# A change to a kernel

A Trainium2 kernel in raw Bass. Each change is traced through the code before it is run; then its result is given, and at the end why.

## The inputs

From the reference program:

~~~python
kernel_name = 'mk_conv_preact_d4_conv_nchw64_r2_d1e8b8'
~~~

The reference program's inputs, by name, type and shape:

~~~text
x: float32 [32, 32, 32, 32]
L0_conv_Wg: float32 [32, 8]
L0_conv_bg: float32 [8]
L0_conv_Wexp: float32 [8, 32, 32, 3, 3]
L0_conv_bexp: float32 [8, 32]
L1_conv_w_route: float32 [4, 32]
L1_conv_b_route: float32 [4]
L1_conv_w_experts: float32 [4, 32, 32, 3, 3]
L2_conv_codebook: float32 [512, 32]
L3_conv_w_grid: float32 [18, 32]
L3_conv_b_grid: float32 [18]
L3_conv_w_conv: float32 [32, 32, 3, 3]
~~~

## The kernel

This version passes the check below. Parts that the changes do not touch are left out, as marked.

~~~python
from contextlib import ExitStack
import numpy as np
import concourse.bass as bass
from concourse import mybir
ALU = mybir.AluOpType
ACT = mybir.ActivationFunctionType
AX = mybir.AxisListType
# ... lines 8 to 13 stand in the diff
GROUPS = B // IMG
P = IMG * C
# ... lines 16 to 26 left out
G1 = W + 2
TAPS = 9
CODES = 512
CCH = CODES // 128
TILES = PIX // 128
CORN = 4
TROWS = 9 * 128
XP3 = TROWS + G1 + 2
ROW = TAPS * CORN * C
TC = TAPS * C
# ... lines 37 to 42 stand in the diff
def build(nc, A, out):
    ctx = ExitStack()
    with ctx:
        def sb(name, shape, dt=F32):
            return ctx.enter_context(nc.sbuf_tensor(name, shape, dt))
        def bank(name):
            return ctx.enter_context(nc.psum_tensor(name, [128, 512], F32))
        def sem(name):
            return ctx.enter_context(nc.semaphore(name))
        ident = sb("ident_sb", [128, 128])
# ... lines 53 to 59 stand in the diff
        bexp = sb("bexp_sb", [128, 2])
        wg = sb("wg_sb", [3 * C, E0])
        bg = sb("bg_sb", [PATCHES, IMG, E0])
# ... lines 63 to 72 stand in the diff
        xres = sb("xres", [128, PIX])
        xfin = sb("xfin", [128, PIX])
        xlast = sb("xlast", [128, PIX])
# ... lines 76 to 79 left out
        nr = sb("nr", [128, 4])
# ... lines 81 to 92 stand in the diff
        rt_t = sb("rt_t", [IMG * E0, PATCHES])
# ... lines 94 to 99 left out
        xp1 = sb("xp1", [128, G1 * G1])
        sm1 = sb("sm1", [128, 4, E1])
# ... lines 102 to 108 stand in the diff
        xp3 = sb("xp3", [128, XP3])
        NK = IMG * TILES * TAPS
        pos = sb("pos", [128, 2, IMG, TILES * TAPS])
# ... lines 112 to 114 left out
        idx = sb("idx_sb", [128, IMG, TILES, TAPS])
        wq = sb("wq", [128, IMG, TILES, TAPS * CORN])
        idx_slot = sb("idx_slot", [128, TILES, TAPS], U32)
# ... lines 118 to 128 stand in the diff
        loaded = sem("loaded")
        zeroed = sem("zeroed")
        sq_ready = sem("sq_ready")
        norms_ready = sem("norms_ready")
# ... lines 133 to 162 left out
        score_done = sem("score_done")
        onehot_ready = sem("onehot_ready")
# ... lines 165 to 181 stand in the diff
        conv3_done = sem("conv3_done")
        fin_ready = sem("fin_ready")
        stored = sem("stored")
# ... lines 185 to 204 stand in the diff
            for dst, src in (
                (ident[:], A["ident"]), (pick[:], A["pick_expert"]), (sume[:], A["sum_experts"]),
                (same[:], A["same_image"]), (rank[:], A["first_rank"]), (grid[:], A["grid"]),
                (w0[:], A["Wexp"]), (bexp[:], A["bexp"]), (bg[:], A["bg"].partition_broadcast(PATCHES)),
            ):
                sp.dma_start(dst, src).then_inc(loaded, 16)
            sp.wait_ge(zeroed, 1)
            for i in range(IMG):
                r = slice(C * i, C * (i + 1))
                sp.dma_start(wgrid[r, 2 * TAPS * i:2 * TAPS * (i + 1)], A["w_grid"]).then_inc(loaded, 16)
            sp.dma_start(wg[2 * C:3 * C, :], A["Wg"]).then_inc(loaded, 16)
            def load_x(g):
# ... lines 217 to 225 stand in the diff
                sp.sem_inc(sp_passed, 1)
                sp.dma_start(win_dram.rearrange("i (c n) s -> (i c) (n s)", c=C),
                             win.rearrange("p n s -> p (n s)")).then_inc(win_out, 16)
                sp.wait_ge(win_out, 16 * (g + 1))
                sp.sem_inc(sp_passed, 1)
                sp.wait_ge(tabled[IMG - 1], 16 * g)
                sp.sem_inc(sp_passed, 1)
                for i in range(IMG):
                    for dy in range(3):
                        n = CUT if dy == 2 else CUT - 1
                        sp.dma_start(xs0[C * dy:C * (dy + 1), i, :, 0:n],
                                     win_dram[i].rearrange("(p c) s -> c p s", c=C)[:, :, dy * WIN:dy * WIN + n]
                                     ).then_inc(xs0_loaded, 16)
                sp.wait_ge(yc_done, NV * (g + 1) + AHEAD)
                sp.wait_ge(y_in, 16 * g)
                for i in range(IMG):
                    sp.dma_start(y_dram[i].rearrange("(p c) s -> c p s", c=C),
                                 yc[C * i:C * (i + 1), :].rearrange("c (p s) -> c p s", s=PS * PS)
# ... lines 244 to 296 stand in the diff
                r = slice(C * i, C * (i + 1))
                act.dma_start(wmix[r], A["w_mix"]).then_inc(loaded, 16)
# ... lines 299 to 306 stand in the diff
                act.dma_start(wc[0:n, r, :], A["w_conv"][128 * r:128 * r + n, :]).then_inc(loaded, 16)
            act.wait_ge(loaded, LOADS)
# ... lines 309 to 321 stand in the diff
                    for i in range(IMG):
                        n = IMG * (NV * g + v) + i
                        for h in range(2):
                            act.wait_ge(conv0_done, 2 * n + h + 1)
                            if h == 0:
# ... lines 327 to 398 stand in the diff
                for h in range(2):
                    dve.bn_stats(stats[:, h, :], src[:, h * 512:(h + 1) * 512])
# ... lines 401 to 403 left out
                dve.tensor_scalar(ve[:], mv[:, 1:2], EPS, None, ALU.add).then_inc(var_ready, 1)
# ... lines 405 to 412 left out
                dve.drain()
# ... lines 414 to 432 stand in the diff
                dve.drain()
# ... lines 434 to 442 left out
                dve.tensor_reduce(win[:, :, WIN * WIN].rearrange("p (v h) -> p v h", h=NV),
                                  bass.AP(a.tensor, a.offset, [a.ap[0], [PS * NV, NV], [1, NV], [NV, WIN]]),
                                  AX.X, ALU.add)
# ... lines 446 to 451 stand in the diff
                dve.drain()
# ... lines 453 to 456 left out
                dve.tensor_tensor(lg[:, 1], lg[:, 0], per_image(mx[:, 0]), ALU.subtract).then_inc(diff_ready, 1)
# ... lines 458 to 469 left out
                dve.tensor_tensor(lg[:, 5], lg[:, 4], per_image(mx[:, 1]), ALU.mult).then_inc(route_ready, 1)
                dve.wait_ge(route_t, g + 1)
                dve.tensor_copy(rt_t[:], P0[0:IMG * E0, 64:64 + PATCHES]).then_inc(route_t_sb, 1)
                dve.wait_ge(route_b, g + 1)
                dve.tensor_copy(rtb[:], P1[:, 0:2 * IMG * PATCHES].rearrange("p (k n) -> p k n", n=PATCHES)
# ... lines 475 to 480 stand in the diff
                        e = ex0[:, i % 2].rearrange("p h (n s) -> p h n s", s=PS * PS)
# ... lines 482 to 495 stand in the diff
                dve.tensor_reduce(sm1[:, 0, 0:1], grid1, AX.XY, ALU.add)
                dve.drain()
                dve.tensor_scalar(sm1[:, 3, :], wroute[:], sm1[:, 0, 0:1], 1.0 / PIX, ALU.mult, ALU.mult
                                  ).then_inc(pooled, 1)
                dve.wait_ge(rlog_ready, g + 1)
                dve.tensor_tensor(sm1[:, 1, :], P0[:, 0:E1], broute[:], ALU.add).then_inc(z_ready, 1)
                dve.wait_ge(ez_ready, g + 1)
                dve.tensor_scalar(sm1[:, 2, :], sm1[:, 2, :], 1.0, None, ALU.add)
                dve.drain()
                dve.reciprocal(sm1[:, 0, :], sm1[:, 2, :])
                dve.drain()
                dve.tensor_scalar(mix[:], wmix[:, 0, :], sm1[:, 0, 0:1], None, ALU.mult)
                for e in range(1, E1):
                    dve.drain()
                    dve.scalar_tensor_tensor(out=mix[:], in0=wmix[:, e, :], scalar=sm1[:, 0, e:e + 1], in1=mix[:],
                                             op0=ALU.mult, op1=ALU.add)
                dve.drain()
# ... lines 513 to 548 stand in the diff
                ht = TILES // 2
                for h in range(2):
                    for a in range(2):
                        src = PP[h][:, 0:ht * IMG * 2 * TAPS].rearrange(
# ... lines 553 to 560 stand in the diff
                                      grid[:, a:a + 1, :].broadcast_to([128, IMG, TILES * TAPS]), ALU.add)
# ... lines 562 to 588 left out
                for q in range(CORN):
                    wy = (far if q // 2 else over)[:, 1]
                    wx = (far if q % 2 else over)[:, 0]
                    dve.tensor_tensor(wq[:].rearrange("p i t (k q) -> p (i t k) q", q=CORN)[:, :, q], wx, wy, ALU.mult)
                dve.drain()
# ... lines 594 to 646 stand in the diff
                    m = pe.matmul(P0[0:PATCHES, E0 * i:E0 * (i + 1)], xs0[2 * C:3 * C, i, :, CUT - 1],
# ... lines 648 to 650 left out
                pe.sem_inc(pe_passed, 1)
                pe.transpose(P0[0:IMG * E0, 64:64 + PATCHES], lg[:, 5].rearrange("p i e -> p (i e)"),
                             ident[0:PATCHES, 0:PATCHES]).then_inc(route_t, 1)
                pe.wait_ge(route_t_sb, g + 1)
                pe.wait_ge(cells_sb, 3 * IMG * g)
# ... lines 656 to 659 left out
                pe.sem_inc(pe_passed, 1)
                def conv(v, i):
                    n = IMG * (NV * g + v) + i
                    pe.wait_ge(relu_done, 2 * (n - 1) + AHEAD)
# ... lines 664 to 670 left out
                def add_up(v, i):
                    n = IMG * (NV * g + v) + i
                    pe.wait_ge(gated, n + 1)
                    if i == 0:
                        pe.wait_ge(yc_done, NV * g + v + AHEAD)
# ... lines 676 to 679 left out
                with pe.Fori(0, NV) as v:
                    for i in range(IMG):
# ... lines 682 to 689 stand in the diff
                grid1 = xp1[:].rearrange("p (h w) -> p h w", w=G1)
                for h in range(2):
                    for k in range(TAPS):
# ... lines 693 to 747 stand in the diff
                    n = IMG * 2 * TAPS
# ... lines 749 to 778 stand in the diff
    pick = np.zeros((IMG * E0, 2 * IMG, 128), f)
# ... lines 780 to 791 left out
    return {
# ... lines 793 to 796 left out
        "code_iota": np.tile(np.arange(CODES, dtype=f), (128, 1)),
# ... lines 798 to 828 left out
~~~

## The check

Each version is built for the chip and then run in the instruction-level simulator with its race detector on. The run must end, and the outputs must be finite and agree with the reference within bounds. A version can fail by a data race, a semaphore race, a deadlock, NaN or inf, wrong values, a read of memory that it has not written, or a refusal by the build. The simulator fills memory that was never written with NaN and refuses most reads of bytes that still belong to an earlier tile.

## Change 1, to the kernel above

~~~diff
--- before.py
+++ after.py
@@ -8,6 +8,8 @@
 F32 = mybir.dt.float32
 I32 = mybir.dt.int32
 U32 = mybir.dt.uint32
+BF16 = mybir.dt.bfloat16
+F16 = mybir.dt.float16
 B, C, H, W = 32, 32, 32, 32
 PIX = H * W
 IMG = 4
@@ -37,6 +39,7 @@
 EPS = 1e-5
 AHEAD = 3
 STORED_AHEAD = 16 * (IMG + 1)
+PARTS = 3
 INPUTS = ["x", "Wg", "bg", "Wexp", "bexp", "w_route", "b_route", "w_mix", "codebook", "codebook_t",
           "w_grid", "b_grid", "w_conv", "ident", "pick_expert", "sum_experts", "same_image",
           "code_iota", "first_rank", "grid"]
@@ -53,7 +56,7 @@
         pick = sb("pick_sb", [IMG * E0, 2 * IMG, 128])
         sume = sb("sume_sb", [128, C])
         same = sb("same_sb", [128, 128])
-        iota = sb("iota_sb", [128, CODES])
+        iota = sb("iota_sb", [128, CODES], F16)
         rank = sb("rank_sb", [PATCHES, IMG, E0])
         grid = sb("grid_sb", [128, 2, TILES * TAPS])
         w0 = sb("w0", [3 * C, 3, 2, 128])
@@ -63,10 +66,10 @@
         wmix = sb("wmix", [128, E1, TC])
         wroute = sb("wroute", [128, E1])
         broute = sb("broute", [128, E1])
-        cb2 = sb("cb2", [C + 1, CODES])
-        cbsq = sb("cbsq", [C, CODES])
+        cb2 = sb("cb2", [128, CODES])
         negone = sb("negone", [C, 1])
-        codes = sb("codes", [128, CCH, C])
+        codes = sb("codes", [128, CCH * C])
+        codes_b = sb("codes_b", [128, PARTS, CCH * C], BF16)
         wgrid = sb("wgrid", [128, IMG * 2 * TAPS])
         bgrid = sb("bgrid", [128, 2 * TAPS])
         wc = sb("wc", [128, 3, C])
@@ -81,12 +84,12 @@
         xp0 = sb("xp0", [128, G0 * G0])
         arena = sb("arena", [128, IMG * PATCHES * CUT])
         xs0 = arena[0:3 * C, :].rearrange("p (i n s) -> p i n s", i=IMG, s=CUT)
-        onehot = arena[:, 0:2 * CODES].rearrange("p (b n) -> p b n", b=2)
-        onehot_t = arena[:, 2 * CODES:4 * CODES].rearrange("p (b n) -> p b n", b=2)
-        o3 = 4 * CODES
-        xs3 = arena[:, o3:o3 + 2 * TROWS].rearrange("p (b n) -> p b n", b=2)
-        o3 += 2 * TROWS
-        cells = arena[:, o3:o3 + TROWS]
+        xs3 = arena[:, 0:2 * TROWS].rearrange("p (b n) -> p b n", b=2)
+        cells = arena[:, 2 * TROWS:3 * TROWS]
+        cbsq = arena[0:C, 0:CODES]
+        iota_f = arena[:, CODES:2 * CODES]
+        qx = arena[:, 0:PIX].rearrange("p (t c) -> p t c", c=128)
+        codes_rest = arena[:, 2 * CODES:2 * CODES + CCH * C]
         rowsum = sb("rowsum", [128, G0, NV])
         lg = sb("lg", [PATCHES, 6, IMG, E0])
         mx = sb("mx", [PATCHES, 3, IMG])
@@ -102,7 +105,10 @@
         mix = sb("mix", [128, TC])
         bd1 = sb("bd1", [128, TAPS, 128])
         xn2 = sb("xn2", [128, PIX])
-        xs2 = sb("xs2", [C + 1, 2, 128])
+        xs2 = sb("xs2", [128, IMG, 128])
+        onehot = sb("onehot", [128, 2, CODES], BF16)
+        onehot_t = sb("onehot_t", [128, 2, CODES], BF16)
+        ident_b = sb("ident_b", [128, 128], BF16)
         top = sb("top", [128, 2, 8])
         code = sb("code", [128, 2, 8], U32)
         q2 = sb("q2", [128, PIX])
@@ -118,11 +124,12 @@
         w_slot = sb("w_slot", [128, TILES, TAPS * CORN])
         ring = sb("ring", [128, TILES, ROW])
         pair = sb("pair", [128, TAPS, 2, C])
-        samp = sb("samp", [128, 2, TC])
-        samp_t = sb("samp_t", [128, 3, 256])
+        samp = sb("samp", [128, TC])
+        samp_t = sb("samp_t", [128, 3, 128])
         fin = sb("fin", [128, PIX])
-        P0, P1, P2, P3, P4, PT, PT2, PO = [bank(f"bank{n}") for n in range(8)]
-        PP = [P0, P1, P2, P3]
+        P0, P1, P2, P3, P4, P5, PT, PO = [bank(f"bank{n}") for n in range(8)]
+        PP = [P0, P1, P2, P3, P4]
+        SCORES = [P0, P1, P3, P5]
         win_dram = nc.dram_tensor("windows", [IMG, C * PATCHES, WROW], F32).ap()
         y_dram = nc.dram_tensor("y_patches", [IMG, C * PATCHES, PS * PS], F32).ap()
         table = [nc.dram_tensor(f"cells_{i}", [TROWS, CORN * C], F32).ap() for i in range(IMG)]
@@ -165,17 +172,18 @@
         turned = sem("turned")
         turned_sb = sem("turned_sb")
         q_done = sem("q_done")
-        q_sb = sem("q_sb")
+        qx_ready = sem("qx_ready")
+        qx_turned = sem("qx_turned")
         xn3_ready = sem("xn3_ready")
         flat3_ready = sem("flat3_ready")
         off_done = sem("off_done")
-        off_read = sem("off_read")
-        xs3_loaded = sem("xs3_loaded")
+        xs3_loaded = [sem("xs3_loaded_even"), sem("xs3_loaded_odd")]
         cells_t = sem("cells_t")
         cells_sb = sem("cells_sb")
         tabled = [sem(f"tabled{i}") for i in range(IMG)]
         granted = sem("granted")
-        gathered = [sem(f"gathered{t}") for t in range(TILES)]
+        gathered = [sem("gathered_even"), sem("gathered_odd")]
+        tile_ready = sem("tile_ready")
         samp_ready = sem("samp_ready")
         samp_turned = sem("samp_turned")
         samp_sb = sem("samp_sb")
@@ -185,20 +193,15 @@
         pe_passed, dve_passed = sem("pe_passed"), sem("dve_passed")
         pool_passed, sp_passed = sem("pool_passed"), sem("sp_passed")
         block = ctx.enter_context(nc.Block())
-        def schedule(eng, front, late, back):
-            for part in front:
-                part(0)
-            late(0)
+        def schedule(eng, front, tile, end):
+            front(0, lambda i, t: None, lambda i: None)
             with eng.Fori(0, GROUPS - 1) as g:
-                for i in range(IMG):
-                    back(g, i, stage=True)
-                    if i < IMG - 1:
-                        front[i](g + 1)
-                late(g + 1)
+                front(g + 1, lambda i, t: tile(g, i, t), lambda i: end(g, i))
             for i in range(IMG):
-                back(GROUPS - 1, i, stage=i < IMG - 1)
-        def view0(t, i, v):
-            pass
+                tile(GROUPS - 1, i, 0)
+                with eng.Fori(1, TILES) as t:
+                    tile(GROUPS - 1, i, t)
+                end(GROUPS - 1, i)
         @block.sync
         def _(sp):
             sp.sem_inc(stored, STORED_AHEAD)
@@ -217,9 +220,8 @@
                 sp.wait_ge(x3_ready, g)
                 sp.dma_start(xres[:], A["x"].rearrange("(g p) n -> g p n", p=P)[bass.ds(g, 1)]
                              .rearrange("g p n -> (g p) n")).then_inc(x_loaded, 16)
-            def front0(g):
-                if isinstance(g, int):
-                    load_x(g)
+            def front(g, tile, end):
+                load_x(g)
                 sp.wait_ge(win_ready, g + 1)
                 sp.sem_inc(sp_passed, 1)
                 sp.wait_ge(xs0_loaded, 16 * 3 * IMG * g)
@@ -244,53 +246,63 @@
                                  ).then_inc(y_out, 16)
                 sp.wait_ge(y_out, 16 * IMG * (g + 1))
                 sp.dma_start(yb[:], y_dram.rearrange("i (c n) s -> (i c) (n s)", c=C)).then_inc(y_in, 16)
-            def front1(g):
+                end(0)
+                end(1)
+                def shift(i):
+                    if i >= 2:
+                        sp.wait_ge(cells_t, IMG * g + i - 1)
+                    for q in range(CORN):
+                        f = (q // 2) * G1 + q % 2
+                        sp.dma_start(xs3[C * q:C * (q + 1), i % 2, :],
+                                     xp3[C * i:C * (i + 1), f:f + TROWS]).then_inc(xs3_loaded[i % 2], 16)
+                def write_table(i):
+                    sp.wait_ge(cells_sb, 3 * (IMG * g + i + 1))
+                    sp.sem_inc(sp_passed, 1)
+                    if not isinstance(g, int):
+                        sp.wait_ge(samp_ready, TILES * (IMG * (g - 1) + i + 1))
+                        sp.sem_inc(sp_passed, 1)
+                    sp.dma_start(table[i].rearrange("(n p) c -> p n c", p=128),
+                                 cells.rearrange("p (n c) -> p n c", c=128)).then_inc(tabled[i], 16)
+                sp.wait_ge(xn3_ready, g + 1)
+                shift(0)
+                shift(1)
+                for i in range(IMG):
+                    write_table(i)
+                    if i + 2 < IMG:
+                        shift(i + 2)
+                    if i == 0:
+                        end(2)
+                end(3)
+            def tile(g, i, t):
                 pass
-            def write_table(g, i):
-                sp.wait_ge(xn3_ready, g + 1)
-                if i >= 2:
-                    sp.wait_ge(cells_t, IMG * g + i - 1)
-                for q in range(CORN):
-                    f = (q // 2) * G1 + q % 2
-                    sp.dma_start(xs3[C * q:C * (q + 1), i % 2, :],
-                                 xp3[C * i:C * (i + 1), f:f + TROWS]).then_inc(xs3_loaded, 16)
-                sp.wait_ge(cells_sb, 3 * (IMG * g + i + 1))
-                sp.sem_inc(sp_passed, 1)
-                if isinstance(g, int):
-                    assert g == 0
-                else:
-                    sp.wait_ge(samp_ready, TILES * (IMG * (g - 1) + i + 1))
-                    sp.sem_inc(sp_passed, 1)
-                sp.dma_start(table[i].rearrange("(n p) c -> p n c", p=128),
-                             cells.rearrange("p (n c) -> p n c", c=128)).then_inc(tabled[i], 16)
-            def front2(g):
-                for i in range(IMG - 1):
-                    write_table(g, i)
-            def late(g):
-                write_table(g, IMG - 1)
-            def back(g, i, stage):
-                if i == 0 and not isinstance(g, int):
-                    load_x(g + 1)
-                sp.wait_ge(fin_ready, TILES // 2 * (IMG * g + i + 1) + AHEAD)
+            def end(g, i):
+                sp.wait_ge(fin_ready, TILES * (IMG * g + i + 1))
                 sp.wait_ge(stored, 16 * (IMG * g + i) + STORED_AHEAD)
                 rows = A["out"].rearrange("(n p) m -> n p m", p=C)
                 sp.dma_start(rows[bass.ds(IMG * g + i, 1)].rearrange("n p m -> (n p) m"),
                              fin[C * i:C * (i + 1), :]).then_inc(stored, 16)
-            schedule(sp, [front0, front1, front2], late, back)
+            schedule(sp, front, tile, end)
             sp.wait_ge(stored, 16 * B + STORED_AHEAD)
         @block.gpsimd
         def _(pool):
+            def seen(n):
+                pool.wait_ge(gathered[n % 2], 16 * TAPS * (TILES * IMG // 2 * g + n // 2 + 1))
+                pool.sem_inc(tile_ready, 1)
             with pool.Fori(0, GROUPS) as g:
                 for i in range(IMG):
                     pool.wait_ge(tabled[i], 16 * (g + 1))
                     for t in range(TILES):
-                        pool.wait_ge(granted, IMG * TILES * g + TILES * i + t + 1)
+                        n = TILES * i + t
+                        pool.wait_ge(granted, IMG * TILES * g + n + 1)
                         pool.sem_inc(pool_passed, 1)
                         for k in range(TAPS):
                             pool.indirect_dma_start(
                                 ring[:, t, CORN * C * k:CORN * C * (k + 1)], None, table[i],
                                 bass.IndirectOffsetOnAxis(ap=idx_slot[:, t, k:k + 1], axis=0),
-                            ).then_inc(gathered[t], 16)
+                            ).then_inc(gathered[t % 2], 16)
+                        if n > 0:
+                            seen(n - 1)
+                seen(IMG * TILES - 1)
         @block.scalar
         def _(act):
             for i in range(IMG):
@@ -299,8 +311,9 @@
                 act.dma_start(wroute[r], A["w_route"]).then_inc(loaded, 16)
             act.dma_start(broute[:], A["b_route"].partition_broadcast(128)).then_inc(loaded, 16)
             act.dma_start(cb2[0:C, :], A["codebook_t"]).then_inc(loaded, 16)
-            act.dma_start(codes[:], A["codebook"].rearrange("(k p) c -> p k c", p=128)).then_inc(loaded, 16)
-            act.dma_start(iota[:], A["code_iota"]).then_inc(loaded, 16)
+            act.dma_start(codes[:].rearrange("p (k c) -> p k c", c=C),
+                          A["codebook"].rearrange("(k p) c -> p k c", p=128)).then_inc(loaded, 16)
+            act.dma_start(iota_f, A["code_iota"]).then_inc(loaded, 16)
             act.dma_start(bgrid[:], A["b_grid"].partition_broadcast(128)).then_inc(loaded, 16)
             for r in range(3):
                 n = min(128, TC - 128 * r)
@@ -309,13 +322,14 @@
             act.sem_inc(relu_done, AHEAD)
             act.sem_inc(turned_sb, AHEAD)
             act.sem_inc(yc_done, AHEAD)
-            act.sem_inc(q_sb, AHEAD)
-            act.sem_inc(samp_sb, AHEAD)
             def root(g, n):
                 act.wait_ge(var_ready, 4 * g + n + 1)
                 act.activation(sd[:], ve[:], ACT.Sqrt).then_inc(sd_ready, 1)
-            def front0(g):
+            def front(g, tile, end):
+                tile(0, 0)
                 root(g, 0)
+                tile(0, 1)
+                tile(0, 2)
                 act.wait_ge(diff_ready, g + 1)
                 act.activation(lg[:, 2], lg[:, 1], ACT.Exp).then_inc(exp_ready, 1)
                 def row(v):
@@ -327,72 +341,83 @@
                                 act.wait_ge(sum0_done, n - 1 + AHEAD)
                             act.activation(ex0[:, i % 2, h, :], PP[2 * (i % 2) + h][:, 0:ROWN], ACT.Relu,
                                            bias=bexp[:, h:h + 1]).then_inc(relu_done, 1)
+                        if i == 1:
+                            tile(0, v + 3)
                     act.wait_ge(sum0_done, IMG * (NV * g + v + 1) + AHEAD)
                     act.wait_ge(win_out, 16 * (g + 1))
                     act.copy(yc[:, bass.ds(v * ROWN, ROWN)], P4[:, 0:ROWN]).then_inc(yc_done, 1)
                 with act.Fori(0, NV) as v:
                     row(v)
-            def front1(g):
+                for t in range(TILES // 2):
+                    tile(1, t)
                 root(g, 1)
                 act.wait_ge(z_ready, g + 1)
                 act.activation(sm1[:, 2, :], sm1[:, 1, :], ACT.Exp, scale=-1.0).then_inc(ez_ready, 1)
+                for t in range(TILES // 2, TILES):
+                    tile(1, t)
                 root(g, 2)
                 act.wait_ge(xn2_ready, g + 1)
                 def stage(t, i):
                     n = IMG * (TILES * g + t) + i
-                    act.wait_ge(score_done, n - 1 + AHEAD)
-                    act.copy(xs2[0:C, i % 2, :], xn2[C * i:C * (i + 1), bass.ds(128 * t, 128)]
+                    act.wait_ge(score_done, n - 3 + AHEAD)
+                    act.copy(xs2[0:C, i, :], xn2[C * i:C * (i + 1), bass.ds(128 * t, 128)]
                              ).then_inc(staged2, 1)
                 def turn(t, i):
                     n = IMG * (TILES * g + t) + i
                     act.wait_ge(turned, n + 1 + AHEAD)
                     act.wait_ge(q_done, n - 1 + AHEAD)
-                    act.copy(onehot_t[:, i % 2, :], PP[2 + i % 2][:, :]).then_inc(turned_sb, 1)
-                def out_q(t):
+                    act.copy(onehot_t[:, i % 2, :], P2[:, :]).then_inc(turned_sb, 1)
+                def codes_out(t):
                     act.wait_ge(q_done, IMG * (TILES * g + t + 1) + AHEAD)
-                    act.copy(q2[:, bass.ds(128 * t, 128)], P4[:, 0:128]).then_inc(q_sb, 1)
-                stage(0, 0)
-                stage(0, 1)
-                def body(t, last):
+                    act.copy(qx[:, bass.ds(t, 1), :].rearrange("p a c -> p (a c)"), P4[:, 0:128]).then_inc(qx_ready, 1)
+                def body(t, first, last):
                     for i in range(IMG):
-                        if i + 2 < IMG:
-                            stage(t, i + 2)
+                        if i == 0:
+                            stage(t, IMG - 1)
                         elif not last:
-                            stage(t + 1, i + 2 - IMG)
+                            stage(t + 1, i - 1)
                         turn(t, i)
-                    out_q(t)
-                with act.Fori(0, TILES - 1) as t:
-                    body(t, False)
-                body(TILES - 1, True)
-            def cells_copy(g, i):
-                n = IMG * g + i
-                for b in range(3):
-                    act.wait_ge(cells_t, n + 1)
-                    if b == 0:
-                        if i > 0:
-                            act.wait_ge(tabled[i - 1], 16 * (g + 1))
-                        else:
-                            act.wait_ge(tabled[IMG - 1], 16 * g)
-                    m = 512 if b < 2 else 128
-                    act.copy(cells[:, 512 * b:512 * b + m], PP[1 + b][:, 0:m]).then_inc(cells_sb, 1)
-            def front2(g):
+                        if i == 1:
+                            tile(2, t)
+                            if not first:
+                                codes_out(t - 1)
+                for i in range(IMG - 1):
+                    stage(0, i)
+                body(0, True, False)
+                with act.Fori(1, TILES - 1) as t:
+                    body(t, False, False)
+                body(TILES - 1, False, True)
+                codes_out(TILES - 1)
                 root(g, 3)
                 act.wait_ge(xn3_ready, g + 1)
                 act.copy(xn2[:].rearrange("p (h w) -> p h w", w=W),
                          xp3[:, 0:G1 * G1].rearrange("p (h w) -> p h w", w=G1)[:, 1:H + 1, 1:W + 1]
                          ).then_inc(flat3_ready, 1)
-                for i in range(IMG - 1):
-                    cells_copy(g, i)
-            def late(g):
-                cells_copy(g, IMG - 1)
-            def back(g, i, stage):
-                with act.Fori(0, TILES // 2) as p:
-                    n = TILES // 2 * (IMG * g + i) + p
-                    act.wait_ge(samp_turned, 2 * n + 2 + AHEAD)
-                    act.wait_ge(conv3_done, n + AHEAD)
-                    act.copy(samp_t[:, 0:2, :], PT[:, :].rearrange("p (r n) -> p r n", r=2)).then_inc(samp_sb, 1)
-                    act.copy(samp_t[0:C, 2, :], PT2[0:C, 0:256]).then_inc(samp_sb, 1)
-            schedule(act, [front0, front1, front2], late, back)
+                def cells_copy(i):
+                    for b in range(3):
+                        act.wait_ge(cells_t, IMG * g + i + 1)
+                        if b == 0:
+                            if i > 0:
+                                act.wait_ge(tabled[i - 1], 16 * (g + 1))
+                            else:
+                                act.wait_ge(tabled[IMG - 1], 16 * g)
+                        m = 512 if b < 2 else 128
+                        act.copy(cells[:, 512 * b:512 * b + m], PP[2 + b][:, 0:m]).then_inc(cells_sb, 1)
+                cells_copy(0)
+                cells_copy(1)
+                for t in range(TILES):
+                    tile(3, t)
+                    if t in (2, 5):
+                        cells_copy(2 if t == 2 else 3)
+            def tile(g, i, t):
+                n = TILES * (IMG * g + i) + t
+                act.wait_ge(samp_turned, n + 1)
+                act.wait_ge(conv3_done, n)
+                act.copy(samp_t[:, 0:2, :], PT[:, 0:256].rearrange("p (r n) -> p r n", r=2)).then_inc(samp_sb, 1)
+                act.copy(samp_t[0:C, 2, :], PT[0:C, 256:384]).then_inc(samp_sb, 1)
+            def end(g, i):
+                pass
+            schedule(act, front, tile, end)
         @block.vector
         def _(dve):
             def norm(g, n, src, dst):
@@ -414,19 +439,28 @@
                 return dve.tensor_scalar(dst, src if len(dst.shape) == 2 else src.rearrange("p (h w) -> p h w", w=W),
                                          mv[:, 0:1], nr[:, 3:4], ALU.subtract, ALU.mult)
             dve.sem_inc(onehot_ready, AHEAD)
-            dve.sem_inc(fin_ready, AHEAD)
-            for t in (wgrid, xp0, xp1, xp3, bd1):
-                dve.memset(t[:], 0.0)
+            for t in (wgrid[:], xp0[:], xp1[:], xp3[:], bd1[:], xs2[:], cb2[C:2 * C, :], cb2[2 * C:, :]):
+                dve.memset(t, 0.0)
+            dve.drain()
             dve.memset(xs2[C:C + 1, :, :], 1.0)
             dve.memset(negone[:], -1.0)
             dve.drain()
             dve.sem_inc(zeroed, 1)
             dve.wait_ge(loaded, LOADS)
-            dve.tensor_tensor(cbsq[:], cb2[0:C, :], cb2[0:C, :], ALU.mult).then_inc(sq_ready, 1)
+            dve.tensor_copy(iota[:], iota_f)
+            dve.tensor_copy(ident_b[:], ident[:])
+            for k in range(PARTS):
+                dve.tensor_copy(codes_b[:, k, :], codes[:] if k == 0 else codes_rest)
+                dve.drain()
+                if k < PARTS - 1:
+                    dve.tensor_tensor(codes_rest, codes[:] if k == 0 else codes_rest, codes_b[:, k, :], ALU.subtract)
+                    dve.drain()
+            dve.tensor_tensor(cbsq, cb2[0:C, :], cb2[0:C, :], ALU.mult).then_inc(sq_ready, 1)
             dve.wait_ge(norms_ready, 1)
             dve.tensor_copy(cb2[C:C + 1, :], P0[C:C + 1, :])
             dve.tensor_scalar(cb2[0:C, :], cb2[0:C, :], 2.0, None, ALU.mult)
-            def front0(g):
+            def front(g, tile, end):
+                tile(0, 0)
                 dve.wait_ge(x_loaded, 16 * (g + 1))
                 grid0 = xp0[:].rearrange("p (h w) -> p h w", w=G0)
                 norm(g, 0, xres[:], grid0[:, 1:H + 1, 1:W + 1])
@@ -446,6 +480,8 @@
                 dve.drain()
                 dve.tensor_scalar(win[:, :, WIN * WIN], win[:, :, WIN * WIN], 1.0 / (WIN * WIN), None, ALU.mult
                                   ).then_inc(win_ready, 1)
+                tile(0, 1)
+                tile(0, 2)
                 dve.wait_ge(logit_ready, g + 1)
                 dve.tensor_tensor(lg[:, 0], P0[0:PATCHES, 0:IMG * E0].rearrange("p (i e) -> p i e", i=IMG),
                                   bg[:], ALU.add)
@@ -475,6 +511,7 @@
                                 ).then_inc(route_ready, 1)
                 dve.drain()
                 with dve.Fori(0, NV) as v:
+                    tile(0, v + 3)
                     for i in range(IMG):
                         n = IMG * (NV * g + v) + i
                         dve.wait_ge(relu_done, 2 * (n + 1) + AHEAD)
@@ -482,14 +519,15 @@
                         r = rtb[:, 2 * i:2 * i + 2, bass.ds(NV * v, NV)].unsqueeze(3)
                         dve.tensor_tensor(e, e, r.broadcast_to([128, 2, NV, PS * PS]), ALU.mult
                                           ).then_inc(gated, 1)
+                end(0)
+                for t in range(TILES // 2):
+                    tile(1, t)
                 dve.wait_ge(y_in, 16 * (g + 1))
                 for v in range(H // PS):
                     x = xres[:, PS * W * v:PS * W * (v + 1)].rearrange("p (r h q) -> p r h q", r=PS, q=PS)
                     y = yb[:, ROWN * v:ROWN * v + PS * PS * (W // PS)].rearrange("p (h r q) -> p r h q", r=PS, q=PS)
                     dve.tensor_tensor(x, x, y, ALU.add)
                 dve.drain()
-            def front1(g):
-                dve.wait_ge(off_done, g)
                 grid1 = xp1[:].rearrange("p (h w) -> p h w", w=G1)[:, 1:H + 1, 1:W + 1]
                 norm(g, 1, xres[:], grid1)
                 dve.drain()
@@ -513,36 +551,46 @@
                 for i in range(IMG):
                     r = slice(C * i, C * (i + 1))
                     dve.tensor_copy(bd1[r, :, r], mix[r, :].rearrange("p (k o) -> p k o", o=C)).then_inc(bd_ready, 1)
+                for t in range(TILES // 2, TILES):
+                    tile(1, t)
                 for h in range(2):
                     dve.wait_ge(conv1_done, 2 * g + h + 1)
                     x = xres[:, 512 * h:512 * (h + 1)]
                     dve.tensor_tensor(x, x, PP[1 + h][:, :], ALU.add).then_inc(x2_ready, 1)
-                dve.drain()
+                end(1)
+                dve.drain()
+                dve.wait_ge(off_done, g)
                 norm(g, 2, xres[:], xn2[:]).then_inc(xn2_ready, 1)
                 def unit(t, i):
                     n = IMG * (TILES * g + t) + i
                     dve.wait_ge(score_done, n + 1 + AHEAD)
                     dve.sem_inc(dve_passed, 1)
-                    dve.max(top[:, i % 2, :], PP[i % 2][:, :])
+                    dve.max(top[:, i % 2, :], SCORES[i][:, :])
                     dve.drain()
-                    dve.max_index(code[:, i % 2, :], top[:, i % 2, :], PP[i % 2][:, :])
+                    dve.max_index(code[:, i % 2, :], top[:, i % 2, :], SCORES[i][:, :])
                     dve.drain()
                     dve.wait_ge(turned, n - 1 + AHEAD)
                     dve.tensor_scalar(onehot[:, i % 2, :], iota[:], code[:, i % 2, 0:1], None, ALU.is_equal
                                       ).then_inc(onehot_ready, 1)
-                with dve.Fori(0, TILES) as t:
+                def units(t):
+                    tile(2, t)
                     for i in range(IMG):
                         unit(t, i)
-            def front2(g):
-                dve.wait_ge(q_sb, TILES * (g + 1) + AHEAD)
-                dve.tensor_tensor(q2[:], q2[:], xn2[:], ALU.subtract)
+                units(0)
+                with dve.Fori(1, TILES) as t:
+                    units(t)
+                end(2)
+                for h in range(2):
+                    c = slice(512 * h, 512 * (h + 1))
+                    dve.wait_ge(qx_turned, 2 * g + h + 1)
+                    dve.tensor_tensor(q2[:, c], PP[h][:, :], xn2[:, c], ALU.subtract)
                 dve.tensor_copy(xlast[P - C:P, :], xfin[P - C:P, :]) if not isinstance(g, int) else None
                 dve.drain()
                 dve.tensor_tensor(q2[:], q2[:], xn2[:], ALU.add)
                 dve.drain()
                 dve.tensor_tensor(xfin[:], xres[:], q2[:], ALU.add).then_inc(x3_ready, 1)
                 dve.drain()
-                dve.wait_ge(xs3_loaded, 16 * CORN * IMG * g)
+                dve.wait_ge(xs3_loaded[1], 16 * CORN * IMG // 2 * g)
                 norm(g, 3, xfin[:], xp3[:, 0:G1 * G1].rearrange("p (h w) -> p h w", w=G1)[:, 1:H + 1, 1:W + 1]
                      ).then_inc(xn3_ready, 1)
                 dve.wait_ge(off_done, g + 1)
@@ -553,8 +601,7 @@
                             "p (t i k a) -> p a i t k", t=ht, i=IMG, a=2)[:, a]
                         dst = pos[:, a].rearrange("p i (t k) -> p i t k", k=TAPS)[:, :, ht * h:ht * (h + 1), :]
                         b = bgrid[:].rearrange("p (k a) -> p a k", a=2)[:, a].unsqueeze(1).unsqueeze(1)
-                        dve.tensor_tensor(dst, src, b.broadcast_to([128, IMG, ht, TAPS]), ALU.add
-                                          ).then_inc(off_read, 1)
+                        dve.tensor_tensor(dst, src, b.broadcast_to([128, IMG, ht, TAPS]), ALU.add)
                 dve.drain()
                 for a in range(2):
                     dve.tensor_tensor(pos[:, a], pos[:, a],
@@ -594,53 +641,53 @@
                 if isinstance(g, int):
                     for t in range(TILES):
                         stage_slot(0, t)
+                for t in range(TILES):
+                    tile(3, t)
+                end(3)
             def stage_slot(i, t):
-                dve.tensor_copy(w_slot[:, t, :], wq[:, i, t, :])
-                dve.tensor_scalar(idx_slot[:, t, :], idx[:, i, t, :], float(G1 + 1), None, ALU.add
-                                  ).then_inc(granted, 1)
-            def late(g):
-                pass
-            def back(g, i, stage):
-                def residual(p):
-                    n = TILES // 2 * (IMG * g + i) + p
-                    dve.wait_ge(conv3_done, n + 1 + AHEAD)
-                    if p == 0:
-                        dve.wait_ge(stored, 16 * (IMG * (g - 1) + i + 1) + STORED_AHEAD)
-                    src = xlast if i == IMG - 1 and not (isinstance(g, int)) else xfin
-                    r = slice(C * i, C * (i + 1))
-                    c = slice(256 * p, 256 * (p + 1))
-                    dve.tensor_tensor(fin[r, c], src[r, c], PO[r, 0:256], ALU.add).then_inc(fin_ready, 1)
-                for t in range(TILES):
-                    n = TILES * (IMG * g + i) + t
-                    dve.wait_ge(gathered[t], 16 * TAPS * (IMG * g + i + 1))
-                    s = ring[:, t, :].rearrange("p (n c) -> p n c", c=C)
-                    w = w_slot[:, t, :].unsqueeze(2).broadcast_to([128, TAPS * CORN, C])
-                    dve.tensor_tensor(s, s, w, ALU.mult)
-                    dve.drain()
-                    s = ring[:, t, :].rearrange("p (k y n) -> p k y n", k=TAPS, y=2)
-                    dve.tensor_tensor(pair[:].rearrange("p k x c -> p k (x c)"), s[:, :, 0], s[:, :, 1], ALU.add)
-                    dve.drain()
-                    if stage:
-                        stage_slot((i + 1) % IMG, t)
-                    dve.wait_ge(samp_turned, n - 1 + AHEAD)
-                    dve.tensor_tensor(samp[:, t % 2, :].rearrange("p (k c) -> p k c", c=C), pair[:, :, 0], pair[:, :, 1],
-                                      ALU.add).then_inc(samp_ready, 1)
-                    dve.drain()
-                    if t % 2 and t > 1:
-                        residual(t // 2 - 1)
-                residual(TILES // 2 - 1)
-            schedule(dve, [front0, front1, front2], late, back)
+                dve.tensor_copy(w_slot[:, bass.ds(t, 1), :], wq[:, i, bass.ds(t, 1), :])
+                dve.tensor_scalar(idx_slot[:, bass.ds(t, 1), :], idx[:, i, bass.ds(t, 1), :], float(G1 + 1), None,
+                                  ALU.add).then_inc(granted, 1)
+            def residual(g, i, t):
+                dve.wait_ge(conv3_done, TILES * (IMG * g + i) + t + 1)
+                src = xlast if i == IMG - 1 and not isinstance(g, int) else xfin
+                r = slice(C * i, C * (i + 1))
+                dve.tensor_tensor(fin[r, bass.ds(128 * t, 128)], src[r, bass.ds(128 * t, 128)], PO[r, 0:128],
+                                  ALU.add).then_inc(fin_ready, 1)
+            def tile(g, i, t):
+                first = isinstance(t, int) and t == 0
+                n = TILES * (IMG * g + i) + t
+                dve.wait_ge(tile_ready, n + 1)
+                s = ring[:, bass.ds(t, 1), :].rearrange("p a (n c) -> p (a n) c", c=C)
+                w = w_slot[:, bass.ds(t, 1), :].rearrange("p a n -> p (a n)").unsqueeze(2)
+                dve.tensor_tensor(s, s, w.broadcast_to([128, TAPS * CORN, C]), ALU.mult)
+                dve.drain()
+                s = ring[:, bass.ds(t, 1), :].rearrange("p a (k y n) -> p (a k) y n", k=TAPS, y=2)
+                dve.tensor_tensor(pair[:].rearrange("p k x c -> p k (x c)"), s[:, :, 0], s[:, :, 1], ALU.add)
+                dve.drain()
+                if not (isinstance(g, int) and i == IMG - 1):
+                    stage_slot((i + 1) % IMG, t)
+                dve.wait_ge(samp_turned, n)
+                dve.tensor_tensor(samp[:].rearrange("p (k c) -> p k c", c=C), pair[:, :, 0], pair[:, :, 1],
+                                  ALU.add).then_inc(samp_ready, 1)
+                if first:
+                    dve.wait_ge(stored, 16 * (IMG * (g - 1) + i + 1) + STORED_AHEAD)
+                else:
+                    residual(g, i, t - 1)
+            def end(g, i):
+                residual(g, i, TILES - 1)
+            schedule(dve, front, tile, end)
         @block.tensor
         def _(pe):
             pe.sem_inc(sum0_done, AHEAD)
             pe.sem_inc(score_done, AHEAD)
             pe.sem_inc(q_done, AHEAD)
             pe.sem_inc(turned, AHEAD)
-            pe.sem_inc(samp_turned, AHEAD)
-            pe.sem_inc(conv3_done, AHEAD)
             pe.wait_ge(sq_ready, 1)
-            pe.matmul(P0[C:C + 1, :], negone[:], cbsq[:], start=True, stop=True).then_inc(norms_ready, 1)
-            def front0(g):
+            pe.matmul(P0[C:C + 1, :], negone[:], cbsq, start=True, stop=True).then_inc(norms_ready, 1)
+            def front(g, tile, end):
+                for t in range(3):
+                    tile(0, t)
                 pe.wait_ge(xs0_loaded, 16 * 3 * IMG * (g + 1))
                 pe.sem_inc(pe_passed, 1)
                 for i in range(IMG):
@@ -682,8 +729,12 @@
                         conv(v, i)
                         if i:
                             add_up(v, i - 1)
+                        if i == 1:
+                            tile(0, v + 3)
                     add_up(v, IMG - 1)
-            def front1(g):
+                end(0)
+                for t in range(TILES // 2):
+                    tile(1, t)
                 pe.wait_ge(pooled, g + 1)
                 pe.matmul(P0[:, 0:E1], same[:], sm1[:, 3, :], start=True, stop=True).then_inc(rlog_ready, 1)
                 pe.wait_ge(bd_ready, IMG * (g + 1))
@@ -693,55 +744,59 @@
                         y = H // 2 * h + k // 3
                         m = pe.matmul(PP[1 + h][:, :], bd1[:, k, :], grid1[:, y:y + H // 2, k % 3:k % 3 + W],
                                       start=(k == 0), stop=(k == TAPS - 1))
+                        if k == TAPS // 2:
+                            tile(1, TILES // 2 + 2 * h)
                     m.then_inc(conv1_done, 1)
+                    tile(1, TILES // 2 + 2 * h + 1)
+                end(1)
                 pe.wait_ge(x2_ready, 2 * (g + 1))
                 def scores(t, i):
                     n = IMG * (TILES * g + t) + i
                     pe.wait_ge(staged2, n + 1)
-                    pe.wait_ge(onehot_ready, n - 1 + AHEAD)
-                    pe.matmul(PP[i % 2][:, :], xs2[:, i % 2, :], cb2[:], start=True, stop=True).then_inc(score_done, 1)
+                    pe.wait_ge(onehot_ready, n - 3 + AHEAD)
+                    pe.matmul(SCORES[i][:, :], xs2[:, i, :], cb2[:], start=True, stop=True).then_inc(score_done, 1)
                 def turn(t, i):
                     n = IMG * (TILES * g + t) + i
                     pe.wait_ge(onehot_ready, n + 1 + AHEAD)
-                    pe.wait_ge(turned_sb, n - 1 + AHEAD)
+                    pe.wait_ge(turned_sb, n + AHEAD)
                     for c in range(CCH):
-                        m = pe.transpose(PP[2 + i % 2][:, 128 * c:128 * (c + 1)],
-                                         onehot[:, i % 2, 128 * c:128 * (c + 1)], ident[:])
+                        m = pe.matmul(P2[:, 128 * c:128 * (c + 1)], onehot[:, i % 2, 128 * c:128 * (c + 1)],
+                                      ident_b[:], start=True, stop=True)
                     m.then_inc(turned, 1)
                 def pick_code(t, i):
                     n = IMG * (TILES * g + t) + i
                     pe.wait_ge(turned_sb, n + 1 + AHEAD)
                     if i == 0:
-                        pe.wait_ge(q_sb, TILES * g + t + AHEAD)
+                        pe.wait_ge(qx_ready, TILES * g + t)
                     for c in range(CCH):
-                        m = pe.matmul(P4[C * i:C * (i + 1), 0:128], codes[:, c, :],
-                                      onehot_t[:, i % 2, 128 * c:128 * (c + 1)],
-                                      start=(c == 0), stop=(c == CCH - 1))
+                        for k in range(PARTS):
+                            m = pe.matmul(P4[:, C * i:C * (i + 1)], onehot_t[:, i % 2, 128 * c:128 * (c + 1)],
+                                          codes_b[:, k, C * c:C * (c + 1)],
+                                          start=(c == 0 and k == 0), stop=(c == CCH - 1 and k == PARTS - 1))
                     m.then_inc(q_done, 1)
                 def body(t, first):
                     for i in range(IMG):
                         scores(t, i)
-                        if i > 0 or not first:
-                            turn(t if i else t - 1, (i - 1) % IMG)
-                        if i > 1 or not first:
-                            pick_code(t if i > 1 else t - 1, (i - 2) % IMG)
+                        if i >= 2 or not first:
+                            turn(t if i >= 2 else t - 1, (i - 2) % IMG)
+                        if i >= 3 or not first:
+                            pick_code(t if i >= 3 else t - 1, (i - 3) % IMG)
+                        if i == 1:
+                            tile(2, t)
                 body(0, True)
                 with pe.Fori(1, TILES) as t:
                     body(t, False)
+                turn(TILES - 1, IMG - 2)
+                pick_code(TILES - 1, IMG - 3)
                 turn(TILES - 1, IMG - 1)
                 pick_code(TILES - 1, IMG - 2)
                 pick_code(TILES - 1, IMG - 1)
-            def table_t(g, i):
-                n = IMG * g + i
-                pe.wait_ge(xs3_loaded, 16 * CORN * (n + 1))
-                if i == 0:
-                    pe.wait_ge(off_read, 4 * (g + 1))
-                pe.wait_ge(cells_sb, 3 * n)
-                for c in range(TROWS // 128):
-                    m = pe.transpose(PP[1 + c // 4][:, 128 * (c % 4):128 * (c % 4 + 1)],
-                                     xs3[:, i % 2, 128 * c:128 * (c + 1)], ident[:])
-                m.then_inc(cells_t, 1)
-            def front2(g):
+                pe.wait_ge(qx_ready, TILES * (g + 1))
+                for t in range(TILES):
+                    m = pe.transpose(PP[t // 4][:, 128 * (t % 4):128 * (t % 4 + 1)], qx[:, t, :], ident[:])
+                    if t % 4 == 3:
+                        m.then_inc(qx_turned, 1)
+                end(2)
                 pe.wait_ge(flat3_ready, g + 1)
                 ht = TILES // 2
                 for t in range(TILES):
@@ -749,30 +804,40 @@
                     m = pe.matmul(PP[t // ht][:, n * (t % ht):n * (t % ht + 1)],
                                   xn2[:, 128 * t:128 * (t + 1)], wgrid[:], start=True, stop=True)
                 m.then_inc(off_done, 1)
-                for i in range(IMG - 1):
-                    table_t(g, i)
-            def late(g):
-                table_t(g, IMG - 1)
-            def back(g, i, stage):
-                with pe.Fori(0, TILES // 2) as p:
-                    n = TILES // 2 * (IMG * g + i) + p
-                    for j in range(2):
-                        pe.wait_ge(samp_ready, 2 * n + j + 1)
-                        if j == 0:
-                            pe.wait_ge(samp_sb, 2 * n + AHEAD)
-                        for r in range(2):
-                            pe.transpose(PT[:, 256 * r + 128 * j:256 * r + 128 * (j + 1)],
-                                         samp[:, j, 128 * r:128 * (r + 1)], ident[:])
-                        pe.transpose(PT2[0:C, 128 * j:128 * (j + 1)], samp[:, j, 256:TC], ident[:]
-                                     ).then_inc(samp_turned, 1)
-                    pe.wait_ge(samp_sb, 2 * (n + 1) + AHEAD)
-                    pe.wait_ge(fin_ready, n + AHEAD)
-                    for r in range(3):
-                        k = min(128, TC - 128 * r)
-                        m = pe.matmul(PO[C * i:C * (i + 1), 0:256], wc[0:k, r, :], samp_t[0:k, r, :],
-                                      start=(r == 0), stop=(r == 2))
-                    m.then_inc(conv3_done, 1)
-            schedule(pe, [front0, front1, front2], late, back)
+                def table_t(i):
+                    pe.wait_ge(xs3_loaded[i % 2], 16 * CORN * (IMG // 2 * g + i // 2 + 1))
+                    pe.wait_ge(cells_sb, 3 * (IMG * g + i))
+                    for c in range(TROWS // 128):
+                        m = pe.transpose(PP[2 + c // 4][:, 128 * (c % 4):128 * (c % 4 + 1)],
+                                         xs3[:, i % 2, 128 * c:128 * (c + 1)], ident[:])
+                    m.then_inc(cells_t, 1)
+                table_t(0)
+                table_t(1)
+                for t in range(TILES):
+                    tile(3, t)
+                    if t in (2, 5):
+                        table_t(2 if t == 2 else 3)
+                end(3)
+            def convolve(g, i, t):
+                n = TILES * (IMG * g + i) + t
+                pe.wait_ge(samp_sb, 2 * (n + 1))
+                pe.wait_ge(fin_ready, n)
+                for r in range(3):
+                    k = min(128, TC - 128 * r)
+                    m = pe.matmul(PO[C * i:C * (i + 1), 0:128], wc[0:k, r, :], samp_t[0:k, r, :],
+                                  start=(r == 0), stop=(r == 2))
+                m.then_inc(conv3_done, 1)
+            def tile(g, i, t):
+                if not (isinstance(t, int) and t == 0):
+                    convolve(g, i, t - 1)
+                pe.wait_ge(samp_ready, TILES * (IMG * g + i) + t + 1)
+                for r in range(3):
+                    k = min(128, TC - 128 * r)
+                    m = pe.transpose(PT[0:k, 128 * r:128 * (r + 1)], samp[:, 128 * r:128 * r + k], ident[:])
+                m.then_inc(samp_turned, 1)
+            def end(g, i):
+                convolve(g, i, TILES - 1)
+            schedule(pe, front, tile, end)
 LOADS = 16 * (10 + IMG + 2 * IMG + 5 + 3)
 def constants():
     f = np.float32
~~~

### Trace

**Step 1. The diff in order.**
- Dtypes BF16 and F16 are added; `PARTS = 3`; `iota` becomes F16 and is cast from `iota_f`.
- `cb2` has 128 rows; `cbsq`, `iota_f`, `qx`, `codes_rest` are arena views; `codes_b` is BF16.
- Arena: `xs3` 0:2304, `cells` 2304:3456. `xs2` has 4 slots; `onehot`, `onehot_t`, `ident_b` are BF16; `samp` is single.
- Banks: `PT2` becomes `P5`; `SCORES` = P0, P1, P3, P5; turns use P2, codes P4, cells P2 to P4.
- Semaphores: `qx_ready`, `qx_turned`, `tile_ready` are new; `xs3_loaded` is split even/odd, and `gathered` goes from one per tile slot to two, even and odd; the head starts of `fin_ready`, `samp_turned`, `samp_sb`, `conv3_done` go.
- `schedule` weaves `tile(g, i, t)` and `end(g, i)` of group g into `front(g + 1)` on sync, scalar, vector and tensor.
- Pool: `seen(n - 1)` after tile n is issued.
- Vector: code splitting in setup, woven tiles, a new `tile` and `residual`. Tensor: woven tiles, `convolve`, new turn, pick and table code.

**Step 2. Setup operands.** Does anything read `iota_f`, `codes_rest` or `cbsq` before a write? `iota_f` is loaded by DMA and read after `dve.wait_ge(loaded, LOADS)`. `codes_rest` is first read at k=1, after the k=0 subtract and drain. `cbsq` is read after `sq_ready`. The xs0 DMA over the arena waits for `win_ready`, which vector raises later than all three. Rows 32 to 127 of `cb2` and `xs2` are zeroed, then row 32 of `xs2` is set after a drain. The memsets of `cb2` start at partitions 32 and 64. Space grows by 384 bytes per partition: -2048 +768 -1024 +1024 +4096 +256 -1152 -1536.

**Step 3. Gather semaphores.** Can increments of tile n+2 meet the wait for tile n? Tile n+2 is issued only after `seen(n)`, which runs after tile n+1 is issued. At that wait only tiles up to n have incremented `gathered[n % 2]`. For g=0, n=0 the wait is 144; for n=2 it is 288. The count is whole, as the Trainium skill's DMA page requires when transfers share a semaphore. `seen(7)` needs tile 8 issued, hence grant 9 from tile 0 and `tabled[1]` from the same group's front; neither depends on tile 7.

**Step 4. Code search stage.** Tensor in body(t): scores 0, turn(t-1,2), pick(t-1,1); scores 1, turn(t-1,3), pick(t-1,2), `tile(2, t)`; scores 2, turn(t,0), pick(t-1,3); scores 3, turn(t,1), pick(t,0). Vector does `tile(2, t)` first, then units of t. Its residual of t-1 needs the convolve inside tensor's `tile(2, t)`. What precedes that on tensor waits on vector only for units up to (t-1,3), already done. Scalar's `codes_out(t - 1)` needs pick(t-1,3), which tensor runs before it waits at pick(t,0). No cycle here. Slot reuse: `score_done, n - 3 + AHEAD` means score n-4 is finished, matching four slots; P2 waits for copy n-1.

**Step 5. P4 and qx.** Each image starts its own accumulation in 32 columns of P4, one group after another, so a later start clears bits but not finished data, per the Trainium skill's PSUM page. `qx[:, t, :]` is pixels by 128 channels; transposing it gives channels by pixels in P0 and P1. Vector reads them after `qx_turned`. xs3 overwrites qx only after `xn3_ready`, which follows.

**Step 6. Expert stage, vector side.** In the NV loop vector runs `tile(0, v + 3)` and only afterwards, for each i, the multiply with `.then_inc(gated, 1)`. In that tile t is not an int, so `first` is False and `residual(g, i, t - 1)` runs, waiting on `conv3_done` ≥ TILES*(IMG*g + i) + t. In front(1), with tiles of group 0, v=0, t=3: the wait is `conv3_done` ≥ 3.

**Step 7. Expert stage, tensor side.** Before the loop, `for t in range(3): tile(0, t)`. Tile 0 convolves nothing, tile 1 convolves 0, tile 2 convolves 1: `conv3_done` is 2. The third increment comes from `convolve(g, 0, 2)` at the head of `tile(0, 3)`. In the loop the order is conv(0,0), conv(0,1), then `if i: add_up(v, i - 1)`, then `if i == 1: tile(0, v + 3)`. So add_up(0,0) precedes tile(0,3).

**Step 8. What does add_up(0,0) need?** It waits `gated, n + 1` with n = IMG*(NV*g + v) + i. For front group 1, v=0, i=0, n is 4*NV, so the wait is 4*NV + 1. Group 0 gives 4*NV increments, one per v and i. The next comes from vector's multiply for (v=0, i=0), behind the tile of step 6. The cycle is:
- vector waits for `conv3_done` 3, which comes from tensor's tile(0,3);
- tensor waits at add_up(0,0) for `gated` 4*NV + 1, which comes from vector's multiply after its tile.

**Step 9. Could a head start break it?** The head start `pe.sem_inc(conv3_done, AHEAD)` is removed, and the residual wait has no AHEAD. `gated` is waited for without AHEAD, and the printed `sem_inc` lines for vector do not name it. Queues are in order on both sides, and the waits stand on the issuing sequencers. Scalar supplies relu results and the samp_t copy but increments neither semaphore.

**Step 10. Does front(0) or anything before it escape?** In front(0) `tile` is a no-op lambda, so the loop runs through. Pool then gathers tiles 0 to 3 of group 0: tile_ready 3 comes once tile 3 is issued, and 4 once tile 4 is issued, all with grants 1 to 8 given in front(0). Vector thus passes `tile_ready` and `samp_turned` ≥ 3 (tensor transposed 0, 1, 2) and reaches the residual wait.

**Step 11. Remaining places.** tile(1, ·) stands beside the route and conv1 code. Tensor's tiles 4 and 5 follow conv matmuls that need only `bd_ready`, given before vector's second batch; the order agrees. Table 2 and 3 after tiles 2 and 5 match scalar's cell copies. The xs3 even/odd waits count 64 per image and two images per group.

**Step 12. Weighing.** The cycle of steps 6 to 8 is met on every schedule, at the first trip of the expert loop in front(1). No earlier race or refusal was found. The forecast is that the run stops with vector on `conv3_done` and tensor on `gated`.

Verdict before the run: it deadlocks (chance of passing: 3 in 100).

### Result

The version deadlocked.

~~~text
DeadlockException: Deadlock detected!
simulate(): machine quiescent with 5 timeline(s) still parked — deadlock:
  Core 0: PE waits for DVE, DVE waits for PE.
  The program has branches, so an instruction said to be still to come may never run.
  Core 0: PE is stuck at I-4478 (RegisterAlu, just before kernel.py:724): gated (Sem120) is 20 and must be >= 21. DVE I-2923 (TensorTensor, kernel.py:520) would add 1, but comes 4 instructions after I-5440, where DVE is stuck; 3 more instructions would add to it.
  Core 0: DVE is stuck at I-5440 (FusedRegOps, just before kernel.py:655): conv3_done (Sem159) is 2 and must be >= 3. PE I-4346 (Matmult, kernel.py:827) adds 1 on each pass of its loop, and PE is stuck in that loop at I-4478; 29 more instructions would add to it.
  Core 0: SP is stuck at I-177 (EventSemaphore, just before kernel.py:244): yc_done (Sem122) is 8 and must be >= 13. ACT I-1885 (TensorCopy, kernel.py:348) would add 1, but comes 16 instructions after I-1846, where ACT is stuck.
  Core 0: ACT is stuck at I-1846 (EventSemaphore, just before kernel.py:416): samp_turned (Sem157) is 3 and must be >= 4. PE I-4339 (Matmult, kernel.py:836) adds 1 on each pass of its loop, and PE is stuck in that loop at I-4478; 29 more instructions would add to it.
  Core 0: PL is stuck at I-786 (EventSemaphore, just before kernel.py:299): granted (Sem152) is 12 and must be >= 13. DVE I-2736 (TensorScalarPtr, kernel.py:649) adds 1 on each pass of its loop, and DVE is stuck in that loop at I-5440; 27 more instructions would add to it.
~~~

## Trying a fix

Steps 6 to 8 found this fault. The message matches them: PE at `add_up(0, 0)` has `gated` 20 and needs 21, which DVE gives only after `tile(0, v + 3)`, where DVE has `conv3_done` 2 and needs 3 from PE's own `tile(0, v + 3)`.

~~~diff
--- before.py
+++ after.py
@@ -512,5 +512,4 @@
                 dve.drain()
                 with dve.Fori(0, NV) as v:
-                    tile(0, v + 3)
                     for i in range(IMG):
                         n = IMG * (NV * g + v) + i
@@ -520,4 +519,6 @@
                         dve.tensor_tensor(e, e, r.broadcast_to([128, 2, NV, PS * PS]), ALU.mult
                                           ).then_inc(gated, 1)
+                        if i == 1:
+                            tile(0, v + 3)
                 end(0)
                 for t in range(TILES // 2):
~~~

Vector now gives `gated` for images 0 and 1 before its tile. Scalar's two relu pairs also precede its tile, so tensor passes `add_up(v, 0)` and convolves. No count or space total changes. The printed waits of the route, code search and table stages show no second cycle. The remaining risk is a race or wrong value in code that the stopped run never reached, all of it in woven groups. Chance of passing: 85 in 100.

The patched version passed the check.

The pass confirms that vector's new place for the tile cures the fault. The woven stages behind the loop also ran to their end. The patched version was not run on a chip. "all of it in woven groups" is false: the last group's `tile(GROUPS - 1, i, t)` is unwoven and was not reached either. A place right after image 0's multiply would also break the cycle.

## Why change 1 failed

Each queue passes its waits in order, so two engines hang when each waits for an increment that lies behind the other's wait; the code and the message give this rule. Before the change, `back` ran between the front stages and never inside the expert loop. A chip would hang too; the Trainium skill's page on debugging hangs lists unsatisfiable semaphore waits as a cause. Not run there.

The trace in hindsight. The forecast was right. Steps 6 to 8 decided it, and they hold.

Step 9 rested partly on left-out lines, since it judged `gated` to have no head start from the printed `sem_inc` lines alone. The message's value of 20 after group 0 settles that. Step 10's account of Pool also fits: 8 grants from front(0) plus one from each of tiles 0 to 3 make 12.

Steps 4 and 11 found no cycle in the later stages. The failing run stopped before it met them with woven tiles, so it did not test this. The patched version went through them and passed, which bears out that they hold no cycle.

To carry over. When one pipeline's steps are woven into another's loop on several engines, write both engines' waits and increments in queue order, for the first woven trip and for a later one. Check that neither engine waits for the other's woven step before issuing the increment that the other needs to reach it.
